# A change to a kernel

A Trainium2 kernel in Tile. Each change is traced through the code before it is run; then its result is given, and at the end why.

## The kernel

This version passes the check below. Parts that the changes do not touch are left out, as marked.

~~~python
import math
from contextlib import ExitStack
import numpy as np
import concourse.bass as bass
import concourse.bacc as bacc
import concourse.tile as tile
from concourse import mybir
from concourse.bass_utils import run_bass_kernel_spmd
from concourse.masks import make_identity
from concourse._compat import with_exitstack
F32 = mybir.dt.float32
I32 = mybir.dt.int32
# ... lines 13 to 18 left out
P = 128
T = 256
H = 16
D = 8
BT = 4
BLK = BT * P
E0, FF = 8, 512
E1 = 15
HID = 384
EPS = 1e-5
NEG = -1e30
ROWS = ("b_v0", "b_c", "gamma", "beta", "b_v3", "b_proj", "b_router", "b_r2")
def head_of(m, j):
    return 8 * (m // 2) + 2 * j + m % 2
PERM = np.array([D * head_of(m, j) + d for m in range(4) for j in range(4) for d in range(D)])
def tables(nb):
    f = np.float32
    p = np.arange(P)
    inner = p % 32
    t = {}
    freqs = (f(1.0) / f(10000.0) ** (np.arange(0, D, 2, dtype=f) / f(D))).astype(f)
    ang = np.arange(T, dtype=f)[:, None] * freqs[None, :]
    pair = (p % D) // 2
    t["cos"] = np.cos(ang).astype(f)[:, pair].T
    t["sin"] = np.sin(ang).astype(f)[:, pair].T * np.where(p % 2 == 0, f(-1), f(1))[:, None]
    ang2 = np.arange(nb, dtype=f)[:, None] * freqs[None, :]
    which, sign = (p % D) % (D // 2), np.where(p % D < D // 2, f(1), f(-1))
    t["turn"] = (np.cos(ang2).astype(f)[:, which] + np.sin(ang2).astype(f)[:, which] * sign).T
    shift = np.stack([-((inner == 2 * m) | (inner == 2 * m + 1)).astype(f) for m in range(4)], 1)
    own = {"shift": np.repeat(shift[:, :, None], P, 2)}
    place = np.stack([((inner == 8 + 2 * m) | (inner == 9 + 2 * m)).astype(f) for m in range(4)], 1)
    keys = np.arange(T, dtype=f)
    own["shift3"] = shift[:, :, None] + place[:, :, None] * keys
    m, j = np.meshgrid(np.arange(4), np.arange(4), indexing="ij")
    slope = (0.5 ** (head_of(m, j) + 1.0) * math.sqrt(D)).astype(f)
    hi = (slope.view(np.uint32) + np.uint32(0x800) & np.uint32(0xFFFFF000)).view(f)
    fixed = np.zeros((4, 32), f)
    fixed[:, 8:16:2] = hi.T
    fixed[:, 9:16:2] = (slope - hi).T
    own["fixed"] = np.broadcast_to(np.tile(fixed.reshape(1, 1, P), (1, 2, 1)), (P, 2, P))
    own["slopes"] = np.broadcast_to(fixed.reshape(P, 1), (P, P))
    t["later"] = np.where(p[None, :] > p[:, None], f(NEG), f(0))
    t["laterT"] = t["later"].T
    t["upper"] = (p[:, None] < p[None, :]).astype(f)
    t["pick8"] = np.broadcast_to(np.arange(E0, 0, -1, dtype=f), (P, E0))
    t["pick15"] = np.broadcast_to(np.arange(E1, 0, -1, dtype=f), (P, E1))
    at, n = {}, 0
    for k, v in t.items():
        at[k] = (n, n + v.shape[1])
        n += v.shape[1]
    return np.ascontiguousarray(np.concatenate(list(t.values()), 1), dtype=f), at, own
@with_exitstack
def four_layers(ctx: ExitStack, tc: tile.TileContext, a: dict, out: bass.AP, at: dict):
    nc = tc.nc
    V, S, G, PE = nc.vector, nc.scalar, nc.gpsimd, nc.tensor
    N = a["x"].shape[0]
    NT = N // P
    NBLK = N // BLK
    CAP = max(math.ceil(N * 2 * 1.25 / E0), 1)
    const = ctx.enter_context(tc.tile_pool(name="const", bufs=1))
    wts = ctx.enter_context(tc.tile_pool(name="wts", bufs=1))
    work = ctx.enter_context(tc.tile_pool(name="work", bufs=2))
    small = ctx.enter_context(tc.tile_pool(name="small", bufs=3))
# ... lines 82 to 90 stand in the diff
            xb[i], a["x"][i * BLK : (i + 1) * BLK, :].rearrange("(t p) d -> p t d", p=P)
        )
    def load(name, shape=None, src=None, dtype=F32, tag=None):
        src = a[name] if src is None else src
        t = wts.tile(list(shape or src.shape), dtype, tag=tag or name, name=name)
        nc.sync.dma_start(t, src)
        return t
    for i in range(NBLK):
        load_x(i)
    tab = load("tables")
    def c(name):
        return tab[:, at[name][0] : at[name][1]]
    cols = load("cols")
    rows_w = a["rows"].shape[1]
    rows = load("rows", (P, rows_w), a["rows"].partition_broadcast(P))
    row = {}
    n = 0
    for name in ROWS:
        w = {"b_router": E1, "b_r2": E0}.get(name, P)
        row[name] = rows[:, n : n + w]
        n += w
    def load_moe(l):
        w1 = load(f"W1_{l}", (P, E0, FF), a[f"W1_{l}"].rearrange("e d f -> d e f"), tag="moe1")
        w2 = load(
            f"W2_{l}", (P, E0, FF // P, P), a[f"W2_{l}"].rearrange("e (c p) d -> p e c d", p=P), tag="moe2"
        )
        return w1, w2
    wr0 = load("Wr_0")
    wa0 = load("attn_0")
    moe = {0: load_moe(0)}
    wbc = load("bc_1")
    wr1 = load("router_1")
    sw = load("shared_1")
    ew1 = load("eW1", (P, E1, P), a["eW1"].rearrange("e d h -> d e h"))
    ew2 = load("eW2", (P, E1, P), a["eW2"].rearrange("e h d -> h e d"))
    eb1 = load("eb1")
    eb2 = load("eb2")
    wa2 = load("attn_2")
    wr2 = load("Wr_2")
    b1_2 = load("b1_2")
    b2_2 = load("b2_2")
    wa3 = load("attn_3")
    wproj = load("proj_3")
    ident = const.tile([P, P], F32, tag="ident", name="ident")
# ... lines 135 to 142 stand in the diff
        G.memset(t, 0.0)
        for k in range(2):
            G.memset(t[:, :, :, 32 * k + D : 32 * k + D + 1], 1.0)
        vaug.append(t)
    maxs = []
    for i in range(2):
        t = const.tile([P, 2, P], F32, tag=f"maxs{i}", name=f"maxs{i}")
        nc.sync.dma_start(t, a["fixed"])
        maxs.append(t)
    def rounded(name):
        raw = work.tile(list(a[name].shape), F32, tag="e", bufs=4, name=f"{name}_raw")
        nc.sync.dma_start(raw, a[name])
        t = const.tile(list(a[name].shape), F32R, tag=name, name=name)
        G.tensor_copy(t, raw)
        return t
    shift, shift3, slopes = rounded("shift"), rounded("shift3"), rounded("slopes")
    half = {}
    for name, src in (("ident", ident), ("later", c("later")), ("laterT", c("laterT"))):
        half[name] = const.tile([P, P], BF16, tag=f"{name}16", name=f"{name}16")
        G.tensor_copy(half[name], src)
    def normalize(srcs, dst_of, name):
        n = len(srcs) * BT
        mv = small.tile([P, n, 2], F32, tag="mv", name=f"mv_{name}")
        for i, src in enumerate(srcs):
            st = small.tile([P, BT, 6], F32, tag="bnst", name=f"bnst_{name}_{i}")
# ... lines 168 to 177 stand in the diff
                k = i * BT + t
                V.tensor_scalar(
# ... lines 180 to 195 stand in the diff
            return small.tile([P, n, ne], F32, tag=tag, bufs=2 if tag == "cur" else 1, name=f"{tag}_{nm}")
        def thin(tag):
            return small.tile([P, n], F32, tag=tag, bufs=2, name=f"{tag}_{nm}")
        def over(x):
            return x.unsqueeze(2).to_broadcast([P, n, ne])
        def along(x):
            return x.unsqueeze(1).to_broadcast([P, n, ne])
        lg = wide("lg")
        if bias is None:
            V.tensor_copy(lg, logits)
        else:
            V.tensor_tensor(lg, logits, along(bias), ALU.add)
        mx = thin("mx")
        V.tensor_reduce(mx, lg, AX.X, ALU.max)
        V.tensor_tensor(lg, lg, over(mx), ALU.subtract)
        S.activation(lg, lg, AF.Exp)
        sm = thin("sm")
        V.tensor_reduce(sm, lg, AX.X, ALU.add)
        rs = thin("rs")
        V.reciprocal(rs, sm)
        pr = wide("pr")
        V.tensor_tensor(pr, lg, over(rs), ALU.mult)
        cur, sel = pr, None
        for i in range(k):
            mx = thin("mx")
            V.tensor_reduce(mx, cur, AX.X, ALU.max)
            key = wide("lg")
            V.tensor_tensor(key, cur, over(mx), ALU.is_equal)
            V.tensor_tensor(key, key, along(pick), ALU.mult)
            mk = thin("mk")
            V.tensor_reduce(mk, key, AX.X, ALU.max)
            hot = wide("hot")
            V.tensor_tensor(hot, key, over(mk), ALU.is_equal)
            if i < k - 1:
                nxt = wide("cur")
                V.scalar_tensor_tensor(nxt, hot, -2.0, cur, ALU.mult, ALU.add)
                cur = nxt
            if sel is None:
                sel = wide("sel")
                V.tensor_copy(sel, hot)
            else:
                V.tensor_tensor(sel, sel, hot, ALU.add)
        V.tensor_tensor(gates, pr, sel, ALU.mult)
    def capacity(g):
        def wide(name):
            return work.tile([P, E0, NT], F32, tag="e", bufs=4, name=name)
        def over(x):
            return x.unsqueeze(2).to_broadcast([P, E0, NT])
# ... lines 244 to 250 stand in the diff
        V.memset(thr, 0)
        cmp = wide("cap_cmp")
        for bit in range(29, -1, -1):
            cand = small.tile([P, E0], I32, tag="cap_cand", name=f"cand{bit}")
            V.tensor_scalar(cand, thr, 1 << bit, None, ALU.bitwise_or)
            V.tensor_tensor(cmp, g, over(cand.bitcast(F32)), ALU.is_ge)
            tot = total(cmp, f"b{bit}")
# ... lines 258 to 263 stand in the diff
        V.tensor_tensor(cmp, g, tf, ALU.is_equal)
# ... lines 265 to 271 stand in the diff
        V.memset(keep[:, :, 0:1], 0.0)
        run = wide("cap_run")
        runf = run.rearrange("p e t -> p (e t)")
        V.tensor_tensor_scan(
# ... lines 276 to 282 stand in the diff
        V.tensor_tensor(run, run, cmp, ALU.mult)
        V.tensor_tensor(run, run, above, ALU.add)
        V.tensor_tensor(g, g, run, ALU.mult)
    def spread(l, i, src, name, inner):
# ... lines 287 to 297 stand in the diff
        return work.tile([P, 2, BLK], F32R, tag=f"half{s}", bufs=1, name=f"half{s}_{l}_{i}")
    def queries_keys(l, i):
# ... lines 300 to 350 stand in the diff
            dst = va[:, :, :, 32 * k : 32 * k + D]
            if l == 2:
                V.tensor_copy(dst, src)
# ... lines 354 to 377 stand in the diff
                    s1 = two_banks(f"s1_{nm}_{m}{u}")
                    for q in range(2):
                        for jj in range(2):
                            st = slice(32 * (2 * u + jj), 32 * (2 * u + jj) + 32)
                            lo = q * P if causal else q * T
                            w = P if causal and q == 0 else T
                            PE.matmul(
                                s1[:, jj, lo : lo + w],
                                qx[st, m, q * P : (q + 1) * P],
                                kx[st, m, : w],
                                start=not causal or q == 0, stop=not causal,
                            )
                    if causal:
                        for jj in range(2):
                            st = slice(32 * (2 * u + jj), 32 * (2 * u + jj) + 32)
                            for lo, w in ((0, P), (P, T)):
                                PE.matmul(
                                    s1[:, jj, lo : lo + w], slopes[st, :], shift3[st, m, 0:w],
                                    start=False, stop=False,
                                )
                        for jj in range(2):
                            hide_later(s1[:, jj, :], "later")
                        for q, (lo, hi) in enumerate(((0, P), (P, P + T))):
                            V.tensor_reduce(mraw[:, m, 2 * u : 2 * u + 2, q], s1[:, :, lo:hi], AX.X, ALU.max)
                    else:
                        V.tensor_reduce(
# ... lines 404 to 424 stand in the diff
                        lo, hi = k * T, w if k else T
                        for jj in range(2):
                            st = slice(32 * (2 * u + jj), 32 * (2 * u + jj) + 32)
                            PE.matmul(
                                s2[:, jj, lo:hi], kx[st, m, k * P : (k + 1) * P],
                                qx[st, m, T - (hi - lo) : T],
                                start=k == 0, stop=False,
                            )
                    for jj in range(2):
                        st = slice(32 * (2 * u + jj), 32 * (2 * u + jj) + 32)
                        if causal:
                            for k in range(2):
                                lo, hi = k * T, w if k else T
                                PE.matmul(
                                    s2[:, jj, lo:hi], shift3[st, m, k * P : (k + 1) * P],
                                    top[st, T - (hi - lo) :], start=False, stop=False,
                                )
                            hide_later(s2[:, jj, :], "laterT")
                        else:
                            PE.matmul(
                                s2[:, jj, :].rearrange("p (k q) -> p k q", k=2), shift[st, m, :],
                                top[st, :].unsqueeze(1).to_broadcast([32, 2, T]), start=False, stop=True,
# ... lines 447 to 466 stand in the diff
                        tr[:, (2 * q + half) * P : (2 * q + half + 1) * P],
                        avs[:, half * T + q * P : half * T + (q + 1) * P], ident,
                    )
            t4 = tr.rearrange("p (g s r) -> p g s r", s=2, r=16)
            rc = small.tile([P, 16, 2, 1], F32, tag="rc", name=f"rc_{nm}")
            V.reciprocal(rc, t4[:, :, :, D : D + 1])
            y = work.tile([P, 2, P], F32, tag="y", name=f"y_{nm}")
            V.tensor_tensor(
                y.rearrange("p q (g s d) -> p (q g) s d", s=2, d=D), t4[:, :, :, 0:D],
                rc.to_broadcast([P, 16, 2, D]), ALU.mult,
            )
            xs = xb[i][:, 2 * bb : 2 * bb + 2, :]
# ... lines 479 to 497 stand in the diff
                xb[i][:, t, :], po[:, t * P : (t + 1) * P], gate(t), xb[i][:, t, :], ALU.mult, ALU.add
            )
    def experts(l, i, w1, w2, bias, gate):
# ... lines 501 to 526 stand in the diff
            PE.transpose(tr[:ne, t * P : (t + 1) * P], g[:, t, :], ident)
        gT = work.tile([ne, BLK], F32, tag="gT", bufs=1, name=f"gT{l}_{i}")
        V.tensor_copy(gT, tr[:ne, :])
        return gT
    def add_rows(i, po):
# ... lines 532 to 551 stand in the diff
    V.reciprocal(lam[:, 0:1], lam[:, 0:1])
    V.tensor_scalar(lam[:, 1:2], lam[:, 0:1], -1.0, 1.0, ALU.mult, ALU.add)
    V.tensor_tensor(lam[:, 2:3], lam[:, 1:2], cols[:, 7:8], ALU.mult)
    decay = const.tile([P, BLK], F32, tag="decay", name="decay")
# ... lines 556 to 668 stand in the diff
def layout(i):
    cat, asc = np.concatenate, np.ascontiguousarray
    nb = i["L0_attn_x"].shape[0]
    swap = np.arange(P) ^ 1
    w, b = i["L0_attn_W_qkv"], i["L0_attn_b_qkv"]
    q, k, v = w[:P][PERM], w[P : 2 * P][PERM], w[2 * P :]
    bq, bk, bv = b[:P][PERM], b[P : 2 * P][PERM], b[2 * P :]
    w3, b3 = i["L3_attn_W_attn"], i["L3_attn_b_attn"]
    a = {
# ... lines 678 to 680 left out
        "cols": np.stack(
# ... lines 682 to 684 left out
        "rows": cat(
# ... lines 686 to 695 left out
        "eW1": i["L1_ffn_eW1"],
        "eW2": i["L1_ffn_eW2"],
# ... lines 698 to 702 left out
        "b1_2": i["L2_ffn_b1"].reshape(E0 * FF // P, P).T,
        "W2_2": i["L2_ffn_W2"],
        "b2_2": i["L2_ffn_b2"],
        "attn_3": cat([w3[:, :P][:, PERM], w3[:, P : 2 * P][:, PERM], w3[:, 2 * P :]], 1),
        "proj_3": i["L3_attn_W_proj"],
        "ffn_3": cat(
            [i["L3_ffn_w_gate"].T, i["L3_ffn_w_up"].T,
             i["L3_ffn_w_down"].T.reshape(HID // P, P, P).transpose(1, 0, 2).reshape(P, HID)], 1,
# ... lines 711 to 713 left out
def kernel(**inputs):
    inputs = {n: np.asarray(x) for n, x in inputs.items()}
# ... lines 716 to 718 left out
    for name, x in layout(inputs).items():
        arrays[f"in_{name}"] = x
        args[name] = nc.dram_tensor(f"in_{name}", x.shape, mybir.dt.from_np(x.dtype), kind="ExternalInput").ap()
# ... lines 722 to 726 left out
~~~

## The check

Each version is built for the chip and then run in the instruction-level simulator with its race detector on. The run must end, and the outputs must be finite and agree with the reference within bounds. A version can fail by a data race, a semaphore race, a deadlock, NaN or inf, wrong values, a read of memory that it has not written, or a refusal by the build. The simulator fills memory that was never written with NaN and refuses most reads of bytes that still belong to an earlier tile. Tile gives a tile its slot at its first write; tiles of one tag take their slots in the order in which the code first writes them, while other ready work may be reordered; a deadlock over slots is found when the kernel is built. The race detector takes semaphore waits and drains, with what follows from them, as order. Queue order serves between TensorE's matmuls and transposes, except in the row-tile case below; on another engine it does not order a compute instruction's write after an earlier compute instruction's read, whatever the distance. It also counts as data races, when nothing orders them, two engines on one PSUM bank and 32-partition quadrant, reads included; two matmuls from different row tiles of one tiling mode into one bank and quadrant; and two Pool instructions in which different Q7 cores both read or both write the same 16 partitions, the cores being counted from each operand's start partition. A wait on an engine's compute instruction covers its earlier compute instructions. Most reads of SBUF or PSUM bytes last written under another tensor's name are refused, padding included.

## Change 1, to the kernel above

~~~diff
--- before.py
+++ after.py
@@ -82,9 +82,13 @@
     ps = ctx.enter_context(tc.tile_pool(name="ps", bufs=1, space=PSUM))
     dram = ctx.enter_context(tc.tile_pool(name="dram", bufs=2, space=bass.MemoryType.DRAM))
     def two_banks(name):
-        return ps.tile([P, 2, BLK], F32, tag="s", bufs=3, name=name)
-    def one_bank(name):
-        return ps.tile([P, BLK], F32, tag="o", bufs=2, name=name)
+        return ps.tile([P, 2, BLK], F32, tag="s", bufs=2, name=name)
+    def one_bank(name, tag="ph", bufs=2):
+        return ps.tile([P, BLK], F32, tag=tag, bufs=bufs, name=name)
+    def av_bank(name):
+        return one_bank(name, "av", 1)
+    def po_bank(name):
+        return one_bank(name, "po", 1)
     xb = [const.tile([P, BT, P], F32, tag=f"x{i}", name=f"x{i}") for i in range(NBLK)]
     def load_x(i):
         nc.sync.dma_start(
@@ -135,8 +139,6 @@
     make_identity(nc, ident)
     ones = const.tile([P, P], F32, tag="ones", name="ones")
     V.memset(ones, 1.0)
-    eps = const.tile([P, 1], F32, tag="eps", name="eps")
-    V.memset(eps, EPS)
     vaug = []
     for i in range(2):
         t = const.tile([P, BT, H // 2, 48], F32, tag=f"vaug{i}", name=f"vaug{i}")
@@ -168,10 +170,8 @@
             for t in range(BT):
                 V.bn_stats(st[:, t, :], src[:, t, :])
                 V.bn_aggr(mv[:, i * BT + t, :], st[:, t, :])
-        sd = small.tile([P, n], F32, tag="sd", name=f"sd_{name}")
-        S.activation(sd, mv[:, :, 1], AF.Sqrt, bias=eps)
         rs = small.tile([P, n], F32, tag="rstd", name=f"rstd_{name}")
-        V.reciprocal(rs, sd)
+        V.tensor_scalar(rs, mv[:, :, 1], EPS, -0.5, ALU.add, ALU.pow)
         for i, src in enumerate(srcs):
             dst = dst_of(i)
             for t in range(BT):
@@ -180,16 +180,15 @@
                     dst[:, t, :], src[:, t, :], mv[:, k, 0:1], rs[:, k : k + 1], ALU.subtract, ALU.mult
                 )
     xn, xT = {}, {}
-    def pre_norm(l, blks):
-        for i in blks:
-            xn[i] = work.tile([P, BT, P], F32, tag="xn", bufs=4, name=f"xn{l}_{i}")
-        normalize([xb[i] for i in blks], lambda k: xn[blks[k]], f"{l}_{blks[0]}")
-        for i in blks:
-            tr = one_bank(f"trx{l}_{i}")
-            for t in range(BT):
-                PE.transpose(tr[:, t * P : (t + 1) * P], xn[i][:, t, :], ident)
-            xT[i] = work.tile([P, BLK], F32, tag="xT", bufs=8, name=f"xT{l}_{i}")
-            S.copy(xT[i], tr)
+    def pre_norm(l, i):
+        xn[i] = work.tile([P, BT, P], F32, tag="xn", bufs=2, name=f"xn{l}_{i}")
+        normalize([xb[i]], lambda k: xn[i], f"{l}_{i}")
+        tr = one_bank(f"trx{l}_{i}")
+        for t in range(BT):
+            PE.transpose(tr[:, t * P : (t + 1) * P], xn[i][:, t, :], ident)
+        tag, bufs = ("xT", NBLK) if l % 2 == 0 else ("xTo", 2)
+        xT[l, i] = work.tile([P, BLK], F32, tag=tag, bufs=bufs, name=f"xT{l}_{i}")
+        S.copy(xT[l, i], tr)
     def route(l, n, ne, k, logits, bias, pick, gates):
         nm = f"{l}_{n}_{nc.next_id()}"
         def wide(tag):
@@ -244,7 +243,7 @@
         def total(x, name):
             part = small.tile([P, E0], F32, tag="cap_part", name=f"part_{name}")
             V.tensor_reduce(part, x, AX.X, ALU.add)
-            tot = one_bank(f"tot_{name}")
+            tot = po_bank(f"tot_{name}")
             PE.matmul(tot[:, :E0], ones, part, start=True, stop=True)
             return tot[:, :E0]
         thr = const.tile([P, E0], I32, tag="cap_thr", name="cap_thr")
@@ -258,6 +257,7 @@
             hit = small.tile([P, E0], I32, tag="cap_hit", name=f"hit{bit}")
             V.tensor_scalar(hit, tot, float(CAP), None, ALU.is_ge)
             V.scalar_tensor_tensor(thr, hit, bit, thr, ALU.logical_shift_left, ALU.bitwise_or)
+            yield 1
         tf = over(thr.bitcast(F32))
         above = wide("cap_above")
         V.tensor_tensor(above, g, tf, ALU.is_gt)
@@ -265,7 +265,7 @@
         room = const.tile([P, E0], F32, tag="cap_room", name="cap_room")
         V.tensor_scalar(room, total(above, "above"), -1.0, float(CAP), ALU.mult, ALU.add)
         flat = cmp.rearrange("p e t -> p (e t)")
-        sums = one_bank("cap_sums")
+        sums = po_bank("cap_sums")
         PE.matmul(sums[:, : E0 * NT], ones, flat, start=True, stop=True)
         keep = wide("cap_keep")
         V.memset(keep, 1.0)
@@ -276,7 +276,7 @@
             runf, keep.rearrange("p e t -> p (e t)"), sums[:, : E0 * NT], 0.0, ALU.mult, ALU.add
         )
         V.tensor_tensor(runf, runf, sums[:, : E0 * NT], ALU.subtract)
-        own = one_bank("cap_own")
+        own = po_bank("cap_own")
         PE.matmul(own[:, : E0 * NT], c("upper"), flat, start=True, stop=True)
         V.tensor_tensor(runf, runf, own[:, : E0 * NT], ALU.add)
         V.tensor_tensor(run, run, over(room), ALU.is_lt)
@@ -287,11 +287,13 @@
         mem = dram.tile([P, 2, 2, BLK], F32, tag=name, name=f"{name}m_{l}_{i}")
         for rep in range(2):
             nc.sync.dma_start(mem[:, rep, :, :] if inner else mem[:, :, rep, :], src.bitcast(F32))
-        rows = mem.rearrange("(m d) a b t -> (d a b) m t", m=4)
+        return mem.rearrange("(m d) a b t -> (d a b) m t", m=4)
+    def fetch(l, b):
         got = []
-        for b in range(BLK // T):
-            dst = work.tile([P, 4, T], F32R, tag=f"{name}x", bufs=2, name=f"{name}x_{l}_{i}_{b}")
-            nc.sync.dma_start(dst.bitcast(F32), rows[:, :, b * T : (b + 1) * T])
+        for name, rows in zip("qk", qk[l, b // 2]):
+            dst = work.tile([P, 4, T], F32R, tag=f"{name}x", bufs=2, name=f"{name}x_{l}_{b}")
+            at_ = b % 2 * T
+            nc.sync.dma_start(dst.bitcast(F32), rows[:, :, at_ : at_ + T])
             got.append(dst)
         return got
     def halves(l, i, s):
@@ -300,51 +302,54 @@
         got = []
         for s in range(2):
             x = halves(l, i, s)
-            pq = two_banks(f"pq{s}_{l}_{i}")
             if l == 0:
                 parts = []
                 for k, ang in enumerate(("cos", "sin")):
+                    pq = one_bank(f"pq{s}{k}_{l}_{i}")
                     PE.matmul(
-                        pq[:, k, :], wa0[:, (2 * s + k) * P : (2 * s + k + 1) * P], xT[i], start=True, stop=True
+                        pq, wa0[:, (2 * s + k) * P : (2 * s + k + 1) * P], xT[l, i], start=True, stop=True
                     )
                     u = work.tile([P, BLK], F32, tag="blk", bufs=4, name=f"rope{s}{k}_{i}")
                     V.scalar_tensor_tensor(
                         u.rearrange("p (b t) -> p b t", t=T),
-                        pq[:, k, :].rearrange("p (b t) -> p b t", t=T),
+                        pq.rearrange("p (b t) -> p b t", t=T),
                         cols[:, 2 * s + k : 2 * s + k + 1],
                         c(ang).unsqueeze(1).to_broadcast([P, BLK // T, T]),
                         ALU.add,
                         ALU.mult,
                     )
                     parts.append(u)
+                    yield 2
                 f = work.tile([P, BLK], F32, tag="blk", bufs=4, name=f"rope2{s}_{i}")
                 G.tensor_tensor(f, parts[0], parts[1], ALU.add)
                 S.copy(x[:, 0, :], f)
                 G.tensor_tensor(x[:, 1, :], f, x[:, 0, :].bitcast(F32), ALU.subtract)
             else:
                 w = wa2 if l == 2 else wa3
-                PE.matmul(pq[:, 0, :], w[:, s * P : (s + 1) * P], xT[i], start=True, stop=True)
+                pq = one_bank(f"pq{s}_{l}_{i}")
+                PE.matmul(pq, w[:, s * P : (s + 1) * P], xT[l, i], start=True, stop=True)
                 for b in range(BLK // T):
                     k = slice(b * T, (b + 1) * T)
                     if l == 2:
                         turn = c("turn")[:, i * (BLK // T) + b : i * (BLK // T) + b + 1]
-                        S.activation(x[:, 0, k], pq[:, 0, k], AF.Copy, scale=turn)
+                        S.activation(x[:, 0, k], pq[:, k], AF.Copy, scale=turn)
                         V.scalar_tensor_tensor(
-                            x[:, 1, k], pq[:, 0, k], turn, x[:, 0, k].bitcast(F32), ALU.mult, ALU.subtract
+                            x[:, 1, k], pq[:, k], turn, x[:, 0, k].bitcast(F32), ALU.mult, ALU.subtract
                         )
                 if l == 3:
                     bias = cols[:, 4 + s : 5 + s]
-                    S.activation(x[:, 0, :], pq[:, 0, :], AF.Identity, bias=bias)
+                    S.activation(x[:, 0, :], pq, AF.Identity, bias=bias)
                     V.scalar_tensor_tensor(
-                        x[:, 1, :], pq[:, 0, :], bias, x[:, 0, :].bitcast(F32), ALU.add, ALU.subtract
+                        x[:, 1, :], pq, bias, x[:, 0, :].bitcast(F32), ALU.add, ALU.subtract
                     )
             got.append(spread(l, i, x, "qk"[s], s == 1))
-        return got
+            yield 2
+        qk[l, i] = got
     def values(l, i):
         w = {0: wa0[:, 4 * P : 5 * P], 2: wa2[:, 2 * P : 3 * P], 3: wa3[:, 2 * P : 3 * P]}[l]
         pv = one_bank(f"pv{l}_{i}")
         for t in range(BT):
-            PE.matmul(pv[:, t * P : (t + 1) * P], xT[i][:, t * P : (t + 1) * P], w, start=True, stop=True)
+            PE.matmul(pv[:, t * P : (t + 1) * P], xT[l, i][:, t * P : (t + 1) * P], w, start=True, stop=True)
         va = vaug[i % 2]
         for k in range(2):
             src = pv.rearrange("p (t h k d) -> p t h k d", t=BT, k=2, d=D)[:, :, :, k, :]
@@ -354,24 +359,31 @@
             else:
                 b = row[f"b_v{l}"].rearrange("p (h k d) -> p h k d", k=2, d=D)[:, :, k, :]
                 V.tensor_tensor(dst, src, b.unsqueeze(1).to_broadcast([P, BT, H // 2, D]), ALU.add)
-        return va
+        vals[l, i] = va
+        yield 2
     scale = 1.0 / math.sqrt(D)
     def hide_later(s, which):
         PE.matmul(
             s.rearrange("p (g k) -> p g k", g=2)[:, :, 0:P],
             half["ident"], half[which].unsqueeze(1).to_broadcast([P, 2, P]), start=False, stop=True,
         )
-    def attention(l, i):
-        qxs, kxs = queries_keys(l, i)
-        va = values(l, i)
-        causal = l == 3
-        if causal:
+    qk, vals = {}, {}
+    def prepare(l, i):
+        yield from values(l, i)
+        yield from queries_keys(l, i)
+        if l == 3:
             G.tensor_tensor(
                 xb[i], xb[i], row["b_proj"].unsqueeze(1).to_broadcast([P, BT, P]), ALU.add
             )
+    def attention(l, i, between=None):
+        va = vals[l, i]
+        fetched = [fetch(l, i * (BLK // T) + b) for b in range(BLK // T)]
+        causal = l == 3
         for bb in range(BLK // T):
             nm = f"{l}_{i}_{bb}"
-            qx, kx = qxs[bb], kxs[bb]
+            if bb and between is not None:
+                yield from between
+            qx, kx = fetched[bb]
             mraw = small.tile([P, 4, 4, 2], F32, tag="mraw", bufs=2, name=f"mraw_{nm}")
             for m in range(4):
                 for u in range(2):
@@ -404,21 +416,35 @@
                             mraw[:, m, 2 * u : 2 * u + 2, :], s1.rearrange("p j (q k) -> p j q k", q=2),
                             AX.X, ALU.max,
                         )
+                    yield 1
             mx = maxs[bb]
             parts = mx.rearrange("p q (j r) -> p q j r", r=32)
             raw = mraw.rearrange("p m j q -> p q j m")
             for q in range(2):
                 G.tensor_copy(parts[:, q, :, 0:8:2].bitcast(F32R), raw[:, q])
                 G.tensor_tensor(parts[:, q, :, 1:8:2], raw[:, q], parts[:, q, :, 0:8:2], ALU.subtract)
-            tr = one_bank(f"trm_{nm}")
+            tr = av_bank(f"trm_{nm}")
             for q in range(2):
                 PE.transpose(tr[:, q * P : (q + 1) * P], mx[:, q, :], ident)
             top = work.tile([P, T], F32R, tag="top", name=f"top_{nm}")
             S.copy(top, tr[:, :T])
-            av = one_bank(f"av_{nm}")
+            yield 2
+            av = av_bank(f"av_{nm}")
             w = P + T if causal else 2 * T
+            es = {}
+            def products(m):
+                half, slot = divmod(m, 2)
+                for k in range(2):
+                    w0 = P if causal and k else 0
+                    for j in range(4):
+                        PE.matmul(
+                            av[32 * j : 32 * j + 32, half * T + w0 : (half + 1) * T],
+                            va[:, 2 * bb + k, 4 * half + j, 16 * slot : 16 * slot + 32],
+                            es[m][j // 2][:, j % 2, k * T : k * T + T - w0],
+                            start=k == 0 and slot == 0, stop=k == 1 and slot == 1,
+                        )
             for m in range(4):
-                pr = []
+                es[m] = []
                 for u in range(2):
                     s2 = two_banks(f"s2_{nm}_{m}{u}")
                     for k in range(2):
@@ -447,20 +473,16 @@
                             )
                     e = work.tile([P, 2, 2 * T], F32, tag="e", bufs=4, name=f"e_{nm}_{m}{u}")
                     S.activation(e[:, :, :w], s2[:, :, :w], AF.Exp, scale=scale)
-                    pr.append(e)
-                half, slot = divmod(m, 2)
-                for k in range(2):
-                    w0 = P if causal and k else 0
-                    for j in range(4):
-                        PE.matmul(
-                            av[32 * j : 32 * j + 32, half * T + w0 : (half + 1) * T],
-                            va[:, 2 * bb + k, 4 * half + j, 16 * slot : 16 * slot + 32],
-                            pr[j // 2][:, j % 2, k * T : k * T + T - w0],
-                            start=k == 0 and slot == 0, stop=k == 1 and slot == 1,
-                        )
-            avs = work.tile([P, 2 * T], F32, tag="avs", name=f"avs_{nm}")
+                    es[m].append(e)
+                    yield 1
+                if m:
+                    products(m - 1)
+                    yield 1
+            products(3)
+            yield 1
+            avs = work.tile([P, 2 * T], F32, tag="avs", bufs=1, name=f"avs_{nm}")
             S.copy(avs, av)
-            tr = one_bank(f"tra_{nm}")
+            tr = av_bank(f"tra_{nm}")
             for half in range(2):
                 for q in range(2):
                     PE.transpose(
@@ -479,19 +501,20 @@
             if not causal:
                 G.tensor_tensor(xs, xs, y, ALU.add)
             else:
-                tr = one_bank(f"try_{nm}")
+                tr = av_bank(f"try_{nm}")
                 for q in range(2):
                     PE.transpose(tr[:, q * P : (q + 1) * P], y[:, q, :], ident)
-                yT = work.tile([P, T], F32, tag="yT", name=f"yT_{nm}")
+                yT = work.tile([P, T], F32, tag="yT", bufs=1, name=f"yT_{nm}")
                 S.copy(yT, tr[:, :T])
-                po = one_bank(f"poy_{nm}")
+                po = av_bank(f"poy_{nm}")
                 for q in range(2):
                     PE.matmul(po[:, q * P : (q + 1) * P], yT[:, q * P : (q + 1) * P], wproj, start=True, stop=True)
                 V.tensor_tensor(xs, xs, po[:, :T].rearrange("p (q d) -> p q d", q=2), ALU.add)
-    def logits_of(i, w, ne, po, at_tile):
+            yield 2
+    def logits_of(l, i, w, ne, po, at_tile):
         for t in range(BT):
             k = at_tile + t
-            PE.matmul(po[:, k * ne : (k + 1) * ne], xT[i][:, t * P : (t + 1) * P], w, start=True, stop=True)
+            PE.matmul(po[:, k * ne : (k + 1) * ne], xT[l, i][:, t * P : (t + 1) * P], w, start=True, stop=True)
     def add_gated(i, po, gate):
         for t in range(BT):
             V.scalar_tensor_tensor(
@@ -501,26 +524,27 @@
         nf = FF // P
         for e in range(E0):
             hs = []
-            for f in range(0, nf, 2):
-                hT = work.tile([P, 2, BLK], F32, tag="hT", bufs=2, name=f"hT{l}_{i}_{e}{f}")
-                ph = two_banks(f"ph{l}_{i}_{e}{f}")
-                for k in range(2):
-                    PE.matmul(ph[:, k, :], w1[:, e, (f + k) * P : (f + k + 1) * P], xT[i], start=True, stop=True)
-                    if bias is not None:
-                        S.activation(
-                            hT[:, k, :], ph[:, k, :], AF.Relu, bias=bias[:, e * nf + f + k : e * nf + f + k + 1]
-                        )
-                    hs.append(hT[:, k, :])
+            for f in range(nf):
+                hT = work.tile([P, BLK], F32, tag="hT", bufs=5, name=f"hT{l}_{i}_{e}{f}")
+                ph = one_bank(f"ph{l}_{i}_{e}{f}")
+                PE.matmul(ph, w1[:, e, f * P : (f + 1) * P], xT[l, i], start=True, stop=True)
                 if bias is None:
                     S.activation(hT, ph, AF.Relu)
-            po = one_bank(f"po{l}_{i}_{e}")
+                else:
+                    S.activation(hT, ph, AF.Relu, bias=bias[:, e * nf + f : e * nf + f + 1])
+                hs.append(hT)
+                yield 1
+            po = po_bank(f"po{l}_{i}_{e}")
             for t in range(BT):
                 for f in range(nf):
                     PE.matmul(
                         po[:, t * P : (t + 1) * P], hs[f][:, t * P : (t + 1) * P], w2[:, e, f, :],
                         start=f == 0, stop=f == nf - 1,
                     )
+                if t < BT - 1:
+                    yield 1
             add_gated(i, po, lambda t: gate(e, t))
+            yield 1
     def gates_T(l, i, g, ne):
         tr = one_bank(f"trg{l}_{i}")
         for t in range(BT):
@@ -532,20 +556,17 @@
         xf = xb[i].rearrange("p t d -> p (t d)")
         V.tensor_tensor(xf, xf, po, ALU.add)
     g0 = const.tile([P, E0, NT], F32, tag="g0", name="g0")
-    lg0 = one_bank("lg0")
-    for i in range(0, NBLK, 2):
-        blks = list(range(i, min(i + 2, NBLK)))
-        pre_norm(0, blks)
-        for k in blks:
-            logits_of(k, wr0, E0, lg0, k * BT)
-    route(
-        0, NT, E0, 2, lg0[:, : NT * E0].rearrange("p (t e) -> p t e", e=E0), None, c("pick8"),
-        g0.rearrange("p e t -> p t e"),
-    )
-    capacity(g0)
-    for i in range(NBLK):
-        attention(0, i)
-        experts(0, i, *moe[0], None, lambda e, t, i=i: g0[:, e, i * BT + t : i * BT + t + 1])
+    def route_0():
+        lg = po_bank("lg0")
+        for i in range(NBLK):
+            pre_norm(0, i)
+            logits_of(0, i, wr0, E0, lg, i * BT)
+        route(
+            0, NT, E0, 2, lg[:, : NT * E0].rearrange("p (t e) -> p t e", e=E0), None, c("pick8"),
+            g0.rearrange("p e t -> p t e"),
+        )
+    def ffn_0(i):
+        yield from experts(0, i, *moe[0], None, lambda e, t: g0[:, e, i * BT + t : i * BT + t + 1])
     lam = const.tile([P, 3], F32, tag="lam", name="lam")
     S.activation(lam[:, 0:1], cols[:, 6:7], AF.Exp, scale=-1.0)
     V.tensor_scalar(lam[:, 0:1], lam[:, 0:1], 1.0, None, ALU.add)
@@ -556,113 +577,174 @@
     V.memset(decay, 1.0)
     V.tensor_scalar(decay, decay, lam[:, 0:1], None, ALU.mult)
     V.memset(decay.rearrange("p (b t) -> p b t", t=T)[:, :, 0:1], 0.0)
-    def recurrence(blks):
-        zs = {}
-        for i in blks:
-            pb = one_bank(f"pb_{i}")
-            PE.matmul(pb, wbc[:, 0:P], xT[i], start=True, stop=True)
-            v = work.tile([P, BLK], F32, tag="blk", bufs=4, name=f"v1_{i}")
-            S.activation(v, pb, AF.Identity, bias=lam[:, 2:3], scale=lam[:, 1:2])
-            h = work.tile([P, BLK], F32, tag="blk", bufs=4, name=f"h1_{i}")
-            V.tensor_tensor_scan(h, decay, v, 0.0, ALU.mult, ALU.add)
-            po = one_bank(f"po1_{i}")
-            for t in range(BT):
-                PE.matmul(
-                    po[:, t * P : (t + 1) * P], h[:, t * P : (t + 1) * P], wbc[:, P : 2 * P],
-                    start=True, stop=True,
-                )
-            z = zs[i] = work.tile([P, BT, P], F32, tag="blk", bufs=4, name=f"z_{i}")
-            V.tensor_tensor(z, xn[i], po.rearrange("p (t d) -> p t d", t=BT), ALU.add)
-            G.tensor_tensor(z, z, row["b_c"].unsqueeze(1).to_broadcast([P, BT, P]), ALU.add)
-        normalize([zs[i] for i in blks], lambda k: zs[blks[k]], f"z_{blks[0]}")
-        for i in blks:
-            z = zs[i]
-            G.tensor_tensor(z, z, row["gamma"].unsqueeze(1).to_broadcast([P, BT, P]), ALU.mult)
-            G.tensor_tensor(z, z, row["beta"].unsqueeze(1).to_broadcast([P, BT, P]), ALU.add)
-            G.tensor_tensor(xb[i], xb[i], z, ALU.add)
-    def experts_1(i):
+    cw, g2 = {}, {}
+    def recurrence(i):
+        pre_norm(1, i)
         lg = one_bank(f"lg1_{i}")
-        logits_of(i, wr1, E1, lg, 0)
-        cw = small.tile([P, BT, E1 + 1], F32, tag="cw", name=f"cw_{i}")
-        V.memset(cw[:, :, E1 : E1 + 1], 1.0)
+        logits_of(1, i, wr1, E1, lg, 0)
+        cw[i] = small.tile([P, BT, E1 + 1], F32, tag="cw", name=f"cw_{i}")
+        V.memset(cw[i][:, :, E1 : E1 + 1], 1.0)
         route(
             1, BT, E1, 3, lg[:, : BT * E1].rearrange("p (t e) -> p t e", e=E1), row["b_router"],
-            c("pick15"), cw[:, :, 0:E1],
+            c("pick15"), cw[i][:, :, 0:E1],
         )
-        cT = gates_T(1, i, cw, E1 + 1)
-        for e in range(-1, E1):
+        yield 3
+        pb = one_bank(f"pb_{i}")
+        PE.matmul(pb, wbc[:, 0:P], xT[1, i], start=True, stop=True)
+        v = work.tile([P, BLK], F32, tag="blk", bufs=4, name=f"v1_{i}")
+        S.activation(v, pb, AF.Identity, bias=lam[:, 2:3], scale=lam[:, 1:2])
+        h = work.tile([P, BLK], F32, tag="blk", bufs=4, name=f"h1_{i}")
+        V.tensor_tensor_scan(h, decay, v, 0.0, ALU.mult, ALU.add)
+        yield 2
+        po = one_bank(f"po1_{i}")
+        for t in range(BT):
+            PE.matmul(
+                po[:, t * P : (t + 1) * P], h[:, t * P : (t + 1) * P], wbc[:, P : 2 * P],
+                start=True, stop=True,
+            )
+        z = work.tile([P, BT, P], F32, tag="blk", bufs=4, name=f"z_{i}")
+        V.tensor_tensor(z, xn[i], po.rearrange("p (t d) -> p t d", t=BT), ALU.add)
+        G.tensor_tensor(z, z, row["b_c"].unsqueeze(1).to_broadcast([P, BT, P]), ALU.add)
+        yield 2
+        normalize([z], lambda k: z, f"z_{i}")
+        G.tensor_tensor(z, z, row["gamma"].unsqueeze(1).to_broadcast([P, BT, P]), ALU.mult)
+        G.tensor_tensor(z, z, row["beta"].unsqueeze(1).to_broadcast([P, BT, P]), ALU.add)
+        G.tensor_tensor(xb[i], xb[i], z, ALU.add)
+        yield 1
+    def ffn_1(i):
+        cT = gates_T(1, i, cw[i], E1 + 1)
+        hidden = {}
+        def up(e):
             w1 = sw[:, 0:P] if e < 0 else ew1[:, e, :]
-            w2 = sw[:, P : 2 * P] if e < 0 else ew2[:, e, :]
             b1 = cols[:, 8:9] if e < 0 else eb1[:, e : e + 1]
             ph = one_bank(f"ph1_{i}_{e}")
-            PE.matmul(ph, w1, xT[i], start=True, stop=True)
-            hT = work.tile([P, BLK], F32, tag="hT", bufs=2, name=f"h1T_{i}_{e}")
-            S.activation(hT, ph, AF.Relu, bias=b1)
-            po = one_bank(f"po1_{i}_{e}")
+            PE.matmul(ph, w1, xT[1, i], start=True, stop=True)
+            hidden[e] = work.tile([P, BLK], F32, tag="hT", bufs=5, name=f"h1T_{i}_{e}")
+            S.activation(hidden[e], ph, AF.Relu, bias=b1)
+        up(-1)
+        yield 1
+        for e in range(-1, E1):
+            if e + 1 < E1:
+                up(e + 1)
+                yield 1
+            w2 = sw[:, P : 2 * P] if e < 0 else ew2[:, e, :]
+            po = po_bank(f"po1_{i}_{e}")
             for t in range(BT):
                 s = slice(t * P, (t + 1) * P)
-                PE.matmul(po[:, s], hT[:, s], w2, start=True, stop=e >= 0)
+                PE.matmul(po[:, s], hidden[e][:, s], w2, start=True, stop=e >= 0)
                 if e < 0:
                     PE.matmul(po[:, s], cT[:, s], eb2, start=False, stop=True)
             if e < 0:
                 add_rows(i, po)
             else:
-                add_gated(i, po, lambda t: cw[:, t, e : e + 1])
-    for i in range(0, NBLK, 2):
-        blks = list(range(i, min(i + 2, NBLK)))
-        pre_norm(1, blks)
-        recurrence(blks)
-        for k in blks:
-            experts_1(k)
-    moe[2] = load_moe(2)
-    for i in range(0, NBLK, 2):
-        blks = list(range(i, min(i + 2, NBLK)))
-        pre_norm(2, blks)
-        for k in blks:
-            attention(2, k)
-            lg = one_bank(f"lg2_{k}")
-            logits_of(k, wr2, E0, lg, 0)
-            g = small.tile([P, BT, E0], F32, tag="g2", name=f"g2_{k}")
-            route(
-                2, BT, E0, 1, lg[:, : BT * E0].rearrange("p (t e) -> p t e", e=E0), row["b_r2"],
-                c("pick8"), g,
-            )
-            gT = gates_T(2, k, g, E0)
-            po = one_bank(f"pb2_{k}")
-            for t in range(BT):
-                s = slice(t * P, (t + 1) * P)
-                PE.matmul(po[:, s], gT[:, s], b2_2, start=True, stop=True)
-            add_rows(k, po)
-            experts(2, k, *moe[2], b1_2, lambda e, t, g=g: g[:, t, e : e + 1])
-    w3i = load("ffn_3", dtype=I32, tag="eW1")
-    w3 = wts.tile([P, 3, HID], F32, tag="eW2", name="w3")
-    V.tensor_scalar(w3, w3i.rearrange("p (s h) -> p s h", s=3), float(np.float32(1.0 / 127.0)), None, ALU.mult)
+                add_gated(i, po, lambda t: cw[i][:, t, e : e + 1])
+            yield 1
+    def prepare_2(k):
+        pre_norm(2, k)
+        yield 2
+        yield from prepare(2, k)
+        lg = one_bank(f"lg2_{k}")
+        logits_of(2, k, wr2, E0, lg, 0)
+        g = g2[k] = small.tile([P, BT, E0], F32, tag="g2", bufs=NBLK, name=f"g2_{k}")
+        route(
+            2, BT, E0, 1, lg[:, : BT * E0].rearrange("p (t e) -> p t e", e=E0), row["b_r2"],
+            c("pick8"), g,
+        )
+        yield 2
+        gT = gates_T(2, k, g, E0)
+        po = one_bank(f"pb2_{k}")
+        for t in range(BT):
+            s = slice(t * P, (t + 1) * P)
+            PE.matmul(po[:, s], gT[:, s], b2_2, start=True, stop=True)
+        add_rows(k, po)
+        yield 2
+    def ffn_2(k):
+        yield from experts(2, k, *moe[2], b1_2, lambda e, t: g2[k][:, t, e : e + 1])
+    w3 = {}
+    def weights_3():
+        w3i = load("ffn_3", dtype=I32, tag="eW1")
+        w3[0] = wts.tile([P, 3, HID], F32, tag="eW2", name="w3")
+        V.tensor_scalar(
+            w3[0], w3i.rearrange("p (s h) -> p s h", s=3), float(np.float32(1.0 / 127.0)), None, ALU.mult
+        )
     nh = HID // P
-    def gated(i):
+    def prepare_3(k):
+        pre_norm(3, k)
+        yield 2
+        yield from prepare(3, k)
+    def ffn_3(i):
         hs = []
         for f in range(nh):
             s = slice(f * P, (f + 1) * P)
-            pp = two_banks(f"pp_{i}_{f}")
-            for k in range(2):
-                PE.matmul(pp[:, k, :], w3[:, k, s], xT[i], start=True, stop=True)
-            g = work.tile([P, BLK], F32, tag="blk", bufs=4, name=f"g3_{i}_{f}")
-            S.activation(g, pp[:, 0, :], AF.Silu)
-            if f % 2 == 0:
-                h = work.tile([P, 2, BLK], F32, tag="hT", bufs=2, name=f"h3_{i}_{f}")
-            V.tensor_tensor(h[:, f % 2, :], pp[:, 1, :], g, ALU.mult)
-            hs.append(h[:, f % 2, :])
-        po = one_bank(f"po3_{i}")
+            pg, pu = one_bank(f"pg_{i}_{f}"), one_bank(f"pu_{i}_{f}")
+            PE.matmul(pg, w3[0][:, 0, s], xT[3, i], start=True, stop=True)
+            PE.matmul(pu, w3[0][:, 1, s], xT[3, i], start=True, stop=True)
+            t = work.tile([P, BLK], F32, tag="blk", bufs=4, name=f"t3_{i}_{f}")
+            S.activation(t, pg, AF.Tanh, scale=0.5)
+            V.scalar_tensor_tensor(t, t, 1.0, pg, ALU.add, ALU.mult)
+            h = work.tile([P, BLK], F32, tag="hT", bufs=5, name=f"h3_{i}_{f}")
+            V.tensor_tensor(h, pu, t, ALU.mult)
+            hs.append(h)
+            yield 2
+        po = po_bank(f"po3_{i}")
         for t in range(BT):
             s = slice(t * P, (t + 1) * P)
             for f in range(nh):
-                PE.matmul(po[:, s], hs[f][:, s], w3[:, 2, f * P : (f + 1) * P], start=f == 0, stop=f == nh - 1)
-        add_rows(i, po)
-    for i in range(0, NBLK, 2):
-        blks = list(range(i, min(i + 2, NBLK)))
-        pre_norm(3, blks)
-        for k in blks:
-            attention(3, k)
-            gated(k)
+                PE.matmul(po[:, s], hs[f][:, s], w3[0][:, 2, f * P : (f + 1) * P], start=f == 0, stop=f == nh - 1)
+        xf = xb[i].rearrange("p t d -> p (t d)")
+        V.scalar_tensor_tensor(xf, po, 0.5, xf, ALU.mult, ALU.add)
+        yield 2
+    def side_by_side(*streams):
+        live = [[0.0, total, g] for g, total in streams]
+        while live:
+            x = min(live, key=lambda x: x[0] / x[1])
+            try:
+                x[0] += next(x[2])
+            except StopIteration:
+                live.remove(x)
+    def chain(*gens):
+        for g in gens:
+            yield from g
+    ATT, PREP, FFN0, FFN1, REC, FFN3 = 50, 14, 64, 32, 8, 8
+    route_0()
+    for _ in prepare(0, 0):
+        pass
+    for slot in range(NBLK + NBLK + NBLK + 3):
+        streams = []
+        if slot == 0:
+            streams.append((capacity(g0), 30))
+        if slot < NBLK:
+            nxt = prepare(0, slot + 1) if slot + 1 < NBLK else None
+            streams.append((attention(0, slot, nxt), ATT + PREP))
+        f = slot - 1
+        if 0 <= f < NBLK:
+            streams.append((ffn_0(f), FFN0))
+        elif NBLK <= f < 2 * NBLK:
+            streams.append((ffn_1(f - NBLK), FFN1))
+        elif 2 * NBLK <= f < 3 * NBLK:
+            streams.append((ffn_2(f - 2 * NBLK), FFN0))
+        if slot == NBLK + 1:
+            moe[2] = load_moe(2)
+        if slot == 2 * NBLK + 1:
+            weights_3()
+        k = slot - NBLK
+        if 0 <= k < NBLK:
+            streams.append((recurrence(k), REC))
+        k = slot - NBLK - 2
+        if 0 <= k < NBLK:
+            streams.append((prepare_2(k), PREP + 6))
+        k = slot - NBLK - 3
+        if 0 <= k < NBLK:
+            streams.append((attention(2, k), ATT))
+        k = slot - 2 * NBLK - 2
+        if 0 <= k < NBLK:
+            streams.append((prepare_3(k), PREP + 2))
+        k = slot - 2 * NBLK - 3
+        if 0 <= k < NBLK:
+            streams.append((attention(3, k), ATT))
+            streams.append((ffn_3(k), FFN3))
+        side_by_side(*streams)
+        if 0 <= k < NBLK:
             nc.sync.dma_start(
                 out[k * BLK : (k + 1) * BLK, :].rearrange("(t p) d -> p t d", p=P), xb[k]
             )
~~~

### Trace

1. The diff in order.
 - PSUM pool: tag "s" goes from 3 to 2 slots of two banks. Tag "o" is replaced by "ph" (2), "av" (1) and "po" (1).
 - normalize: the `eps` tile and Sqrt go, and `V.tensor_scalar(rs, ..., EPS, -0.5, ALU.add, ALU.pow)` comes in.
 - pre_norm: one block at a time; "xn" has 2 slots, "xT" NBLK slots for even layers, "xTo" 2 for odd layers.
 - capacity: becomes a generator with a yield per bit, using "po".
 - spread/fetch: DRAM write and read are split; "qx"/"kx" keep 2 slots each.
 - queries_keys, values, attention: become generators. Products lag one `m` behind, and `avs` and `yT` have 1 slot.
 - experts: "hT" becomes `[P, BLK]` with 5 slots, with yields between.
 - Layers 1 to 3: become streams, with "hT" shared by `ffn_1`, `experts` and `ffn_3`.
 - `side_by_side` interleaves the streams over slots 0 to 3*NBLK+2.

2. PSUM count: s 2*2 + ph 2 + av 1 + po 1 = 8 banks of 2 KiB, which is the whole 16 KiB per partition. It fits exactly.

3. normalize: the operands are a strided SBUF input, two immediates and an SBUF output on VectorE. (var + EPS)^-0.5 is the same value as before, and `sd` and `eps` have no remaining reader in the printed lines.

4. NBLK. The left-out input lines decide it. The passing code keeps every layer-0 xT alive in `bufs=8` before the first reader that frees one (`experts(0, i, ...)`), so NBLK is at most 8. A table of `nb` turns, pair loops and 8 slots point to 8 rather than 1 or 2. The slots below are given in NBLK.

5. Does the stream order respect data? ffn_0(k) runs in slot k+1, recurrence(k) in NBLK+k, ffn_1(k) in NBLK+k+1 and prepare_2(k) in NBLK+k+2. attention(2,k) runs in NBLK+k+3, ffn_2(k) in 2*NBLK+k+1, prepare_3(k) in 2*NBLK+k+2, attention(3,k) and ffn_3(k) in 2*NBLK+k+3. Each consumer of xb[k] comes after its producer. The weight reloads at NBLK+1 and 2*NBLK+1 come one slot after the last ffn_0 and ffn_1. This closes.

6. Does `vaug[i % 2]` get overwritten early? prepare_2(k) writes parity k while attention(2,k-1) reads the other parity. At slot 2*NBLK+2, values(3,0) writes vaug[0] while attention(2,NBLK-1) reads parity NBLK-1, which is 1 for an even NBLK. For an even count it is clean.

7. Does tag "e" (4 slots) deadlock in slot 0? cap_cmp holds one through the bit loop, leaving three. es[0] takes two, es[1][0] the third, and es[1][1] waits. `products(0)` needs only es[0] and av, so it can run ahead of that write and free two. The capacity tail needs cmp, above, keep and run together. Attention's weights total 2*24 + 14 = 62 of 64, so it stops at 0.969 while capacity stands at 30/30. The tail is therefore written after the last `products(3)`. No cycle.

8. Tags xT, xTo, xn, blk. xT[2,k] lives from NBLK+2+k to 2*NBLK+1+k, NBLK tiles at most. xTo holds k and k+1. xn holds one for recurrence until z is formed and one short-lived for prepare_2. blk holds at most v, h, z or two rope parts and f. All fit.

9. Tag "hT", 5 slots. `experts` makes four hT per expert. Its po loop runs `for t` outside `for f`, so hs[0] is last read at t=3, after t=0 has read hs[3]: all four must be live together. `ffn_3` makes three (nh = 384/128 = 3) with `yield 2` after each. All three are held until po3, since the first group t=0 already needs hs[2]. Can the two streams be open at once?

10. ffn_2 runs for 2*NBLK <= slot-1 < 3*NBLK, thus slots 2*NBLK+1 to 3*NBLK. ffn_3 runs from slot 2*NBLK+3. For NBLK = 8 these are 17..24 and 19..26, so slots 19 to 24 hold both. The overlap exists for every NBLK of 3 or more.

11. Slot 19 by hand. ffn_2(2) has total 64 and yields 4+3+1 = 8 per expert. ffn_3(0) has total 8 and yields 2, so it advances by 0.25. ffn_2 stands earlier in the list, so it wins ties.
 - Start: ffn_2 writes e0f0 (1/64); later ffn_3 writes h3_0 (0.25).
 - ffn_2 goes on with e0f1..f3: h3_0 plus four is exactly 5 slots. The po products free e0's four. e1 does likewise and ends at 16/64 = 0.25.
 - Tie: ffn_2 writes e2f0 (17/64). ffn_3 is now the minimum of those two and writes h3_1 (0.5) before ffn_2 moves on.
 - ffn_2 then writes e2f1, e2f2 and e2f3.

12. Slots at e2f3: h3_0, e2f0, h3_1, e2f1, e2f2 take all five. What can release one? e2f0..f2 wait for the last products of e2, which need e2f3. h3_0 and h3_1 wait for po3, whose first group reads hs[2] = h3_2. h3_2 is written by the code only after ffn_2 passes 0.5, behind e2f3 and the rest of e2 and e3 in the same tag.

13. Could reordering rescue it? Other ready work may move ahead, but first writes within one tag keep code order, so h3_2 cannot take a slot before e2f3. e2f3 waits for h3_0/h3_1 or its own siblings, and each of these waits for e2f3 or for something behind it. The cycle closes. The other streams hold no hT tile, so their progress frees nothing.

14. Remaining places. gT with 1 slot: gates_T(2,k) is written late in its stream and cT is read early in ffn_1, so no cycle. Tag ph: pg and pu are both written in one chunk and freed by V without another ph tile. The silu form t = (tanh(x/2)+1)*x, times 0.5 at the end, equals the earlier Silu product.

15. Forecast: the numbers and the data order look sound, but the hT tag asks for seven live tiles against five slots while ffn_2 and ffn_3 run side by side. The cycle follows from the written order, not from timing, so the build should find a slot deadlock. The remaining doubt is the unseen NBLK, since fewer than three blocks would avoid the overlap.

Verdict before the run: it deadlocks (chance of passing: 6 in 100).

### Result

The version deadlocked.

~~~text
DeadlockException: Deadlock detected!
Tile hT2_2_23_13539 (needed by I-13542, InstActivation from kernel.py::534) is waiting for a slot of tag 'hT' of pool 'work' (bufs=5); all of that tag's slots are held by h3_0_0_13270, h3_0_1_13508, hT2_2_20_13489, hT2_2_21_13523, hT2_2_22_13535.
Tile pq1_3_1_13616 (needed by I-13617, InstMatmult from kernel.py::330) is waiting for a slot of tag 'ph' of pool 'ps' (bufs=2); all of that tag's slots are held by ph2_2_23_13540, ph2_2_30_13612.
If the tiles on a line above must be live at the same time, raise bufs= for their tag or give some of them another tag.
  line 805, in kernel: with tile.TileContext(nc) as tc:
~~~

## Trying a fix

Steps 12 and 13 found it: hT2_2_23 is e2f3, and the five holders of 'hT' are h3_0_0, h3_0_1 and its three siblings. The 'ph' line follows from it. ffn_3 needs storage outside 'hT'; tag 'eW1', idle after w3i is converted, holds three blocks without growth.

~~~diff
--- before.py
+++ after.py
@@ -675,4 +675,5 @@
     def ffn_3(i):
         hs = []
+        h3 = wts.tile([P, nh, BLK], F32, tag="eW1", name=f"h3_{i}")
         for f in range(nh):
             s = slice(f * P, (f + 1) * P)
@@ -683,5 +684,5 @@
             S.activation(t, pg, AF.Tanh, scale=0.5)
             V.scalar_tensor_tensor(t, t, 1.0, pg, ALU.add, ALU.mult)
-            h = work.tile([P, BLK], F32, tag="hT", bufs=5, name=f"h3_{i}_{f}")
+            h = h3[:, f, :]
             V.tensor_tensor(h, pu, t, ALU.mult)
             hs.append(h)
~~~

ffn_2 keeps all five 'hT' slots and needs four per expert. The three h3 slices take 6 KiB in the 7.5 KiB slot of 'eW1', so SBUF does not grow. Each h3 waits only for w3i or the previous block's po3, both written earlier. The 'po' bank shared across yields also closes no cycle, since its products already have their operands. Risks are a hidden race or numerical fault that the deadlock masked. Chance of passing: 85 in 100.

The patched version was refused by the build.

~~~text
DOES NOT COMPILE: (TensorScalarPtr: I-189)Source Kernel "kernel:"File "kernel.py",line 174 [INTERNAL_ERROR] [NCC_IXCG864] ISA check failed
 6# 0x000055885C91459B in bin/walrus_driver
[cut]
~~~

### A second try, on top of the first

The first fault is gone: no DeadlockException is reported, and a fault that it hid now shows. The message is an ISA check failure, NCC_IXCG864, for TensorScalarPtr I-189 at line 174; its tail is cut. The hunk for normalize starts at line 170 with the t loop, and the first try's patch lies below it, so line 174 is V.tensor_scalar with EPS, -0.5, ALU.add and ALU.pow, set by change 1. Two immediates on a strided SBUF column also occur in the lam line of the passing kernel, so ALU.pow on VectorE is likely what the check refuses. A repair has to give (var + EPS)^-0.5 by accepted instructions. Add on VectorE, Sqrt on ScalarE and V.reciprocal, all in rs, need no further tile. No other printed line uses ALU.pow.

~~~diff
--- before.py
+++ after.py
@@ -172,5 +172,7 @@
                 V.bn_aggr(mv[:, i * BT + t, :], st[:, t, :])
         rs = small.tile([P, n], F32, tag="rstd", name=f"rstd_{name}")
-        V.tensor_scalar(rs, mv[:, :, 1], EPS, -0.5, ALU.add, ALU.pow)
+        V.tensor_scalar(rs, mv[:, :, 1], EPS, None, ALU.add)
+        S.activation(rs, rs, AF.Sqrt)
+        V.reciprocal(rs, rs)
         for i, src in enumerate(srcs):
             dst = dst_of(i)
~~~

The passing kernel used the same Sqrt and reciprocal, and V.tensor_scalar with one immediate and None stands in the lam lines. Working in place in rs adds no tile and no slot wait, and Tile orders the engines. Sqrt and Exp belong to different table sets, so the ScalarE stream gains table loads, which does not touch values. What remains is a refusal, race or wrong value elsewhere that the build had not yet reached. Chance of passing: 84 in 100.

The patched version passed the check.

The run confirms that the patched version builds, simulates free of races and agrees with the reference; the patched version was not run on a chip. Together the two patches cure both faults. They give up the Sqrt-free normalize of the change, but they leave the `eps` tile out as the change did, and they keep `ffn_2` and `ffn_3` side by side. The passing Sqrt had `bias=eps`; here EPS is added on VectorE before it. The lam line named in the second try reads one element per partition, so it shows two immediates accepted but not a strided input. The patched line reads the same strided `mv[:, :, 1]` and is accepted, which clears the stride and leaves the `ALU.pow` operation.

## Why change 1 failed

The rule that decides the deadlock is the stated rule of the check that tiles of one tag are first written in code order. In the earlier kernel `gated` ran only after all layer-2 `experts` calls, so the two never mixed. The second rule is the build's: its ISA check refused the `ALU.add`, `ALU.pow` form on VectorE. Before the change a Sqrt and `V.reciprocal` stood there.

On a chip. The build stops while the instructions are being ordered, so no program exists and nothing reaches a chip.

The trace in hindsight. The forecast of a deadlock was right. Step 11 decided it, with steps 12 and 13 closing the cycle, and these steps hold. Step 4 rested on a guess for the block count. The message settles only that there are at least three blocks, which is all that steps 10 to 13 need; step 6's even count stays a guess. Step 14 looked at `ph` within `ffn_3` alone; the `ph` line in the message follows from the "hT" stall. A second fault was not named. Step 3 judged the `pow` form by its value and its operands, not by whether the build accepts that operation on VectorE; the deadlock hid the refusal until the first patch removed it.

To carry over. When generators that used to run one after another are interleaved, add up, per pool tag, the tiles each stream must hold at once, and step through the scheduler's weights to see whether one stream's partial group can block another's last tile. Treat an operation new to the kernel as a separate doubt, since a deadlock stops the build before the ISA check reaches it.
